# A change to a kernel

A Trainium2 kernel in Tile for eight cores. Each change is traced through the code before it is run; then its result is given, and at the end why.

## The inputs

From the reference program:

~~~python
kernel_name = 'mk_conv_preact_d1_conv_nchw32_a35970'
def setup_float32(seed: int = 0):
    np.random.seed(seed)
    _w = jnp.asarray
    def _rec_inputs():
        import jax
        import jax.numpy as jnp
        _gk = jax.random.key(0)
        x = -0.0002928 + 1 * jax.random.normal(jax.random.fold_in(_gk, 1), (8, 32, 128, 128), jnp.float32)
        return x
    x = _rec_inputs()
    def _L0_conv_setup():
        import jax, jax.numpy as jnp
        import numpy as np
        key = jax.random.key(0)
        k1, k2, k3 = jax.random.split(key, 3)
        x = jax.random.normal(k1, (8, 32, 128, 128), dtype=jnp.float32)
        weight = jax.random.normal(k2, (32, 32, 3, 3), dtype=jnp.float32)
        bias = jax.random.normal(k3, (32,), dtype=jnp.float32)
        return {'x': x, 'weight': weight, 'bias': bias, 'stride': 1, 'padding': 1}
    _L0_conv_all = _L0_conv_setup()
    _L0_conv_in = {k: v for k, v in _L0_conv_all.items() if k in ('weight', 'bias', )}
    del _L0_conv_all
    return {
        "x": x,
        "L0_conv_weight": _L0_conv_in["weight"],
        "L0_conv_bias": _L0_conv_in["bias"],
    }
def setup_inputs():
    return {k: jnp.asarray(v).astype(jnp.bfloat16) for k, v in setup_float32(0).items()}
~~~

## The kernel

This version passes the check below.

~~~python
from concourse import mybir
from concourse.libnrt import (
    PhysicalAddress,
    get_dma_mask_from_physical,
    logical_to_physical_core_id,
)
F32 = mybir.dt.float32
BF16 = mybir.dt.bfloat16
I32 = mybir.dt.int32
ALU = mybir.AluOpType
ACTF = mybir.ActivationFunctionType
ET = mybir.EngineType
CHUNKS = [(0, 6), (6, 11), (11, 16)]
LF, LA, LB = 768, 896, 1472
NEAR, FAR = (4, 5), (2, 3, 6, 7)
def input_shard_spec():
    return {"x": (("core_a", "core_b", "hbm"), None, None, None)}
def kernel(tc, ins, outs):
    nc = tc.nc
    x, w, bias, out = ins["x"], ins["L0_conv_weight"], ins["L0_conv_bias"], outs[0]
    of = out.rearrange("b c (t q i) w -> b t q c (i w)", t=2, q=4)
    xf = x.rearrange("b c (t q i) w -> b t q c (i w)", t=2, q=4)
    v, act, pe = nc.vector, nc.scalar, nc.tensor
    with (
        tc.sbuf_pool(name="sbuf", bufs=1) as pool,
        tc.psum_pool(name="psum", bufs=1) as psum,
        tc.manual_schedule(engines={ET.SP, ET.Activation, ET.DVE, ET.PE, ET.Pool}),
    ):
        def sb(name, shape, dt=F32):
            return pool.tile(shape, dt, name=name)
        x1, x0, y1, y0 = (sb(n, [128, 2048], BF16) for n in ("x1", "x0", "y1", "y0"))
        y0v, y1v, x0v, x1v = (t.rearrange("p (i w) -> p i w", w=128) for t in (y0, y1, x0, x1))
        w4 = sb("w4", [32, 4, 288], BF16)
        bb = sb("bb", [128, 1], BF16)
        bf = sb("bf", [128, 1])
        nc.sync.dma_start(out=x1[:, 0:LA], in_=xf[0, 1, :, :, 0:LA])
        act.dma_start(out=x1[:, LA:LB], in_=xf[0, 1, :, :, LA:LB])
        nc.sync.dma_start(out=x1[:, LB:2048], in_=xf[0, 1, :, :, LB:2048])
        nc.sync.dma_start(out=x0[:, 0:1024], in_=xf[0, 0, :, :, 0:1024])
        it = sb("it", [128, 4, 16, 2], I32)
        ii = sb("ii", [32, 32], I32)
        nc.gpsimd.dma_start(
            out=bb[:], in_=bias.rearrange("(o c u) -> o c u", o=1, u=1).to_broadcast([4, 32, 1])
        )
        nc.gpsimd.iota(it[:], pattern=[[0, 4], [-2, 16], [0, 2]], base=0, channel_multiplier=1)
        nc.gpsimd.iota(ii[:], pattern=[[-1, 32]], base=0, channel_multiplier=1)
        root = nc.sync.partition_id() == 0
        T = [(a * 128, b * 128) for a, b in CHUNKS]
        half = {"l": y1, "t": y0}
        cuts = {
            "f": ("l", [(256, LF)]),
            "g": ("l", [(LF, LB)]),
            "c": ("l", [(LB, 2048)]),
            "h": ("l", [(LF, LB), (LB, 2048)]),
            "t": ("t", T[0:1]),
            "u": ("t", T[1:]),
            "v": ("t", T[1:2]),
            "w": ("t", T[2:]),
        }
        names = {1: "fhtu"} | {r: "fgctu" for r in (4, 5)} | {r: "fgctvw" for r in (2, 3, 6, 7)}
        land = {
            (r, n): sb(f"land_{n}_{r}", [128, cuts[n][1][-1][1] - cuts[n][1][0][0]], BF16)
            for r in names
            for n in names[r]
        }
        edges = sb("edges", [128, 7, 256], BF16)
        groups = [((1,), n) for n in "fh"] + [(NEAR, n) for n in "fgc"] + [((1, *NEAR), n) for n in "tu"]
        groups += [(FAR, n) for n in names[FAR[0]]] + [(tuple(names), "e")]
        with tc.collective(
            replica_groups=[list(range(8))],
            shared_outs=[t[:] for t in land.values()] + [edges[:]],
            sems=len(groups),
        ) as cc:
            nc.gpsimd.dma_start(
                out=w4[:], in_=w.rearrange("o (u c) a b -> o u (c a b)", u=1).to_broadcast([32, 4, 288])
            )
            nc.gpsimd.dma_start(out=x0[:, 1024:2048], in_=xf[0, 0, :, :, 1024:2048])
            eps, warm, red, var, rs = (sb(n, [128, 1]) for n in ("eps", "warm", "red", "var", "rs"))
            gmat = sb("gmat", [128, 128])
            gb = sb("gb", [128, 128], BF16)
            eye = sb("eye", [32, 32], BF16)
            dmx = sb("dmx", [128, 9, 5, 32], BF16)
            xn = sb("xn", [128, 16, 68], BF16)
            zs = sb("zs", [128, 2, 68], BF16)
            sq = sb("sq", [128, 8])
            junk = sb("junk", [128, 1152], BF16)
            junkv = sb("junkv", [128, 1024], BF16)
            dz = sb("dz", [128, 128], BF16)
            v.memset(dz[:], 0.0)
            v.memset(eps[:], 1e-5)
            act.activation(warm[:], eps[:], ACTF.Sqrt)
            v.memset(dmx[:], 0.0)
            v.tensor_scalar(eye[:], ii[:], 0, None, op0=ALU.is_equal)
            v.tensor_scalar(it[:], it[:], 30, None, op0=ALU.bitwise_and)
            itf = it.rearrange("p a b c -> p (a b c)")
            v.tensor_scalar(gb[:], itf, 0, 1.0 / 32768.0, op0=ALU.is_equal, op1=ALU.mult)
            v.tensor_scalar(gmat[:], itf, 0, 1.0 / 32768.0, op0=ALU.is_equal, op1=ALU.mult)
            v.memset(xn[:, :, 66:68], 0.0)
            v.memset(zs[:, :, 66:68], 0.0)
            v.tensor_copy(bf[:], bb[:])
            v.tensor_scalar(y1[:, 256:LF], x1[:, 256:LF], bf[:], None, op0=ALU.add)
            v.tensor_scalar(y1[:, LF:LB], x1[:, LF:LB], bf[:], None, op0=ALU.add)
            v.tensor_scalar(y1[:, LB:2048], x1[:, LB:2048], bf[:], None, op0=ALU.add)
            v.tensor_scalar(y1[:, 0:256], x1[:, 0:256], bf[:], None, op0=ALU.add)
            pw = psum.tile([128, 9, 32], F32, name="pw")
            ps = psum.tile([128, 512], F32, name="ps")
            pd = psum.tile([128, 128], F32, name="pd")
            pst = psum.tile([128, 8], F32, name="pst")
            wv = w4.rearrange("o q (c t) -> o (q c) t", t=9)
            def spin(n):
                for _ in range(n):
                    pe.matmul(pd[:], lhsT=dz[:], rhs=dz[:], start=True, stop=True)
            def wcopy(q, b):
                s = slice(32 * q, 32 * q + 32)
                act.activation(dmx[s, :, b, :], pw[s], ACTF.Copy, scale=1.0 / 256.0)
            def asq(k, src):
                act.activation(junk[:, 0 : src.shape[-1]], src, ACTF.Square, accum_out=sq[:, k : k + 1])
            def vsq(k, src):
                v.scalar_tensor_tensor(
                    junkv[:, 0 : src.shape[-1]], src, 1.0, src, op0=ALU.mult, op1=ALU.mult,
                    accum_out=sq[:, k : k + 1],
                )
            asq(0, x1[:, 0:LA])
            asq(1, x1[:, LA:2048])
            asq(2, x0[:, 1664:2048])
            vsq(3, x0[:, 0:1024])
            vsq(4, x0[:, 1024:1664])
            def sums(lo, hi):
                for n in range(lo, hi):
                    src, k = (x1, x0)[n // 4], 512 * (n % 4)
                    pe.matmul(ps[:], lhsT=gb[:], rhs=src[:, k : k + 512], start=n == 0, stop=n == 7)
            def fold(*ks):
                for k in ks:
                    pe.matmul(pst[:, 0:1], lhsT=gmat[:], rhs=sq[:, k : k + 1], start=k == 0, stop=k == 4)
            spin(24)
            sums(0, 4)
            fold(0)
            sums(4, 6)
            fold(1)
            for t in range(9):
                pe.matmul(pw[:, t, :], lhsT=wv[:, :, t], rhs=eye[:], start=True, stop=True)
            fold(3)
            sums(6, 8)
            fold(2, 4)
            spin(24)
            act.activation(junk[:, 0:512], ps[:], ACTF.Identity, accum_out=red[:])
            wcopy(0, 1)
            wcopy(1, 2)
            v.scalar_tensor_tensor(var[:], red[:], red[:], pst[:, 0:1], op0=ALU.mult, op1=ALU.subtract)
            v.tensor_scalar(var[:], var[:], -1.0, 0.0, op0=ALU.mult, op1=ALU.max)
            act.activation(var[:], var[:], ACTF.Sqrt, bias=eps[:])
            wcopy(2, 3)
            wcopy(3, 4)
            wcopy(3, 0)
            v.tensor_scalar(y0v[:, 0:6, 66:128], x0v[:, 0:6, 66:128], bf[:], None, op0=ALU.add)
            v.reciprocal(rs[:], var[:])
            def norm(dst, src, s=slice(0, 128)):
                v.tensor_scalar(dst, src, red[s], rs[s], op0=ALU.subtract, op1=ALU.mult)
            norm(xn[:, 0:6, 0:66], x1v[:, 0:6, 62:128])
            norm(xn[:, 6:16, 0:66], x1v[:, 6:16, 62:128])
            norm(zs[0:96, :, 0:66], x1v[0:96, 14:16, 62:128], slice(0, 96))
            norm(zs[96:128, :, 0:66], x0v[96:128, 14:16, 62:128], slice(96, 128))
            v.tensor_scalar(y0v[:, 6:16, 66:128], x0v[:, 6:16, 66:128], bf[:], None, op0=ALU.add)
            def dmat(kh, kw):
                return dmx[:, 3 * kh + kw, 1:5, :].rearrange("p q o -> p (q o)")
            def smat(kh, kw):
                return dmx[:, 3 * kh + kw, 0:4, :].rearrange("p q o -> p (q o)")
            def mm(ops):
                for n, (o, l, r) in enumerate(ops):
                    pe.matmul(o, lhsT=l, rhs=r, start=n == 0, stop=n == len(ops) - 1)
            for k, (a, b) in enumerate(CHUNKS):
                pc = psum.tile([128, b - a, 66], F32, name=f"pc{k}")
                ops = []
                for kh in range(3):
                    for kw in range(3):
                        lo = max(a, kh)
                        ops.append((pc[:, lo - a : b - a, :], dmat(kh, kw), xn[:, lo - kh : b - kh, 2 - kw : 68 - kw]))
                if a == 0:
                    for kh in (1, 2):
                        for kw in range(3):
                            ops.append((pc[:, 0:kh, :], smat(kh, kw), zs[:, 2 - kh : 2, 2 - kw : 68 - kw]))
                mm(ops)
                v.scalar_tensor_tensor(
                    y0v[:, a:b, 0:66], pc[:], bf[:], x0v[:, a:b, 0:66], op0=ALU.add, op1=ALU.add
                )
                if k == 0:
                    pb = psum.tile([32, 2, 66], F32, name="pb")
                    mm(
                        [
                            (pb[:, 0:kh, :], dmx[96:128, 3 * kh + kw, 0, :], xn[96:128, 16 - kh : 16, 2 - kw : 68 - kw])
                            for kh in (2, 1)
                            for kw in range(3)
                        ]
                    )
                    v.scalar_tensor_tensor(
                        y1v[0:32, 0:2, 0:66], pb[:], bf[0:32], x1v[0:32, 0:2, 0:66], op0=ALU.add, op1=ALU.add
                    )
            sem = dict(zip(groups, cc.sems))
            sem = {(r, n): s for (p, n), s in sem.items() for r in p}
            for arm in tc.SwitchCoreId([ET.Pool], n=256):
                rank = arm.logical % 8
                base = arm.logical - rank
                phys = [logical_to_physical_core_id(base + r, arm.node_id_4, trn_type="TRN2") for r in range(8)]
                masks = [get_dma_mask_from_physical(p, phys[0]) for p in phys]
                dst = PhysicalAddress.from_phys(phys[0], node_id=arm.node_id_4)
                def send(o, i, s):
                    cc.remote_dma(
                        o, i, remote_sem=s, pid=dst.pnc, routing_id=dst.rid, dma_engine_mask=masks[rank]
                    )
                if rank:
                    for n in names[rank]:
                        h, pieces = cuts[n]
                        for a, b in pieces:
                            o = pieces[0][0]
                            send(land[rank, n][:, a - o : b - o], half[h][:, a:b], sem[rank, n])
                        if n == "t":
                            send(edges[:, rank - 1, :], y1[:, 0:256], sem[rank, "e"])
                else:
                    cc.wait_entry_barrier(synchronizes=[land[1, "f"][:]])
                    for p, n in groups:
                        sends = 1 if n == "e" else len(cuts[n][1])
                        cc.wait_inc(
                            sem[p[0], n],
                            sum(masks[r].bit_count() for r in p) * sends,
                            acquire=[edges[:]] if n == "e" else [land[r, n][:] for r in p],
                        )
        groot = nc.gpsimd.partition_id() == 0
        queue = {"s": (nc.sync, root), "g": (nc.gpsimd, groot)}
        own = {n: (half[h], 1 if h == "l" else 0, p[0][0], p[-1][1]) for n, (h, p) in cuts.items()}
        own["e"] = (y1, 1, 0, 256)
        eo = out.rearrange("b c (t q i) w -> t q (b c) (i w)", t=2, q=4)
        def store(q, r, n):
            eng, cond = queue[q]
            if r == "E":
                i = int(n)
                eng.dma_start(
                    out=eo[1, i, 32:256, 0:256].rearrange("(b c) f -> c b f", c=32),
                    in_=edges[32 * i : 32 * i + 32],
                    cond=cond,
                )
                return
            src, t, lo, hi = own[n]
            r = int(r)
            eng.dma_start(
                out=of[r, t, :, :, lo:hi], in_=land[r, n][:] if r else src[:, lo:hi], cond=cond
            )
        plan = {
            "s": "0f 0g 1f 4f 1h 4g 5g 4c 2g 6g 0t 0e 2c 6c 1t 4t 0v 0w 2t 6t E0 E1 2v 6v 5u 3w 6w 7w",
            "g": "0c 5f 2f 3f 6f 7f 5c 3g 7g 3c 7c 5t 3t 7t E2 E3 4u 1u 3v 7v 2w",
        }
        lists = {q: s.split() for q, s in plan.items()}
        for n in range(max(map(len, lists.values()))):
            for q, todo in lists.items():
                if n < len(todo):
                    store(q, *todo[n])
~~~

## The check

Each version is built for the chip and then run in the instruction-level simulator with its race detector on. The run must end, and the outputs must be finite and agree with the reference within bounds. A version can fail by a data race, a semaphore race, a deadlock, NaN or inf, wrong values, a read of memory that it has not written, or a refusal by the build. The simulator fills memory that was never written with NaN and refuses most reads of bytes that still belong to an earlier tile. Tile gives a tile its slot at its first write; tiles of one tag take their slots in the order in which the code first writes them, while other ready work may be reordered; a deadlock over slots is found when the kernel is built. The race detector takes semaphore waits and drains, with what follows from them, as order. Queue order serves between TensorE's matmuls and transposes, except in the row-tile case below; on another engine it does not order a compute instruction's write after an earlier compute instruction's read, whatever the distance. It also counts as data races, when nothing orders them, two engines on one PSUM bank and 32-partition quadrant, reads included; two matmuls from different row tiles of one tiling mode into one bank and quadrant; and two Pool instructions in which different Q7 cores both read or both write the same 16 partitions, the cores being counted from each operand's start partition. A wait on an engine's compute instruction covers its earlier compute instructions. Most reads of SBUF or PSUM bytes last written under another tensor's name are refused, padding included.

## Change 1, to the kernel above

~~~diff
--- before.py
+++ after.py
@@ -18,8 +18,8 @@
 def kernel(tc, ins, outs):
     nc = tc.nc
     x, w, bias, out = ins["x"], ins["L0_conv_weight"], ins["L0_conv_bias"], outs[0]
-    of = out.rearrange("b c (t q i) w -> b t q c (i w)", t=2, q=4)
-    xf = x.rearrange("b c (t q i) w -> b t q c (i w)", t=2, q=4)
+    of = out.rearrange("b c (t q i) w -> b t c q (i w)", t=2, q=4)
+    xf = x.rearrange("b c (t q i) w -> b t c q (i w)", t=2, q=4)
     v, act, pe = nc.vector, nc.scalar, nc.tensor
     with (
         tc.sbuf_pool(name="sbuf", bufs=1) as pool,
@@ -30,20 +30,24 @@
             return pool.tile(shape, dt, name=name)
         x1, x0, y1, y0 = (sb(n, [128, 2048], BF16) for n in ("x1", "x0", "y1", "y0"))
         y0v, y1v, x0v, x1v = (t.rearrange("p (i w) -> p i w", w=128) for t in (y0, y1, x0, x1))
-        w4 = sb("w4", [32, 4, 288], BF16)
+        wsb = sb("wsb", [32, 288], BF16)
         bb = sb("bb", [128, 1], BF16)
         bf = sb("bf", [128, 1])
         nc.sync.dma_start(out=x1[:, 0:LA], in_=xf[0, 1, :, :, 0:LA])
         act.dma_start(out=x1[:, LA:LB], in_=xf[0, 1, :, :, LA:LB])
         nc.sync.dma_start(out=x1[:, LB:2048], in_=xf[0, 1, :, :, LB:2048])
         nc.sync.dma_start(out=x0[:, 0:1024], in_=xf[0, 0, :, :, 0:1024])
-        it = sb("it", [128, 4, 16, 2], I32)
-        ii = sb("ii", [32, 32], I32)
+        ig = sb("ig", [128, 16], I32)
+        iq = sb("iq", [128, 4], I32)
+        ii = sb("ii", [32, 32, 4], I32)
+        ik = sb("ik", [128, 128], I32)
         nc.gpsimd.dma_start(
-            out=bb[:], in_=bias.rearrange("(o c u) -> o c u", o=1, u=1).to_broadcast([4, 32, 1])
+            out=bb[:], in_=bias.rearrange("(c o u) -> c o u", o=1, u=1).to_broadcast([32, 4, 1])
         )
-        nc.gpsimd.iota(it[:], pattern=[[0, 4], [-2, 16], [0, 2]], base=0, channel_multiplier=1)
-        nc.gpsimd.iota(ii[:], pattern=[[-1, 32]], base=0, channel_multiplier=1)
+        nc.gpsimd.iota(ig[:], pattern=[[-8, 16]], base=0, channel_multiplier=1)
+        nc.gpsimd.iota(iq[:], pattern=[[-1, 4]], base=4, channel_multiplier=1)
+        nc.gpsimd.iota(ii[:], pattern=[[-1, 32], [0, 4]], base=0, channel_multiplier=1)
+        nc.gpsimd.iota(ik[:], pattern=[[-1, 128]], base=0, channel_multiplier=1)
         root = nc.sync.partition_id() == 0
         T = [(a * 128, b * 128) for a, b in CHUNKS]
         half = {"l": y1, "t": y0}
@@ -71,17 +75,19 @@
             shared_outs=[t[:] for t in land.values()] + [edges[:]],
             sems=len(groups),
         ) as cc:
-            nc.gpsimd.dma_start(
-                out=w4[:], in_=w.rearrange("o (u c) a b -> o u (c a b)", u=1).to_broadcast([32, 4, 288])
-            )
+            nc.gpsimd.dma_start(out=wsb[:], in_=w.rearrange("o c a b -> o (c a b)"))
             nc.gpsimd.dma_start(out=x0[:, 1024:2048], in_=xf[0, 0, :, :, 1024:2048])
             eps, warm, red, var, rs = (sb(n, [128, 1]) for n in ("eps", "warm", "red", "var", "rs"))
             gmat = sb("gmat", [128, 128])
             gb = sb("gb", [128, 128], BF16)
-            eye = sb("eye", [32, 32], BF16)
-            dmx = sb("dmx", [128, 9, 5, 32], BF16)
+            rep = sb("rep", [32, 32, 4], BF16)
+            wt = sb("wt", [32, 9, 32], BF16)
+            up, wrap = (sb(n, [128, 128], BF16) for n in ("up", "wrap"))
+            dm = sb("dm", [128, 9, 32, 4], BF16)
             xn = sb("xn", [128, 16, 68], BF16)
-            zs = sb("zs", [128, 2, 68], BF16)
+            zs, z2 = (sb(n, [128, 2, 68], BF16) for n in ("zs", "z2"))
+            qm = sb("qm", [128, 4])
+            m0, m3, n3, rs0 = (sb(n, [128, 1]) for n in ("m0", "m3", "n3", "rs0"))
             sq = sb("sq", [128, 8])
             junk = sb("junk", [128, 1152], BF16)
             junkv = sb("junkv", [128, 1024], BF16)
@@ -89,14 +95,22 @@
             v.memset(dz[:], 0.0)
             v.memset(eps[:], 1e-5)
             act.activation(warm[:], eps[:], ACTF.Sqrt)
-            v.memset(dmx[:], 0.0)
-            v.tensor_scalar(eye[:], ii[:], 0, None, op0=ALU.is_equal)
-            v.tensor_scalar(it[:], it[:], 30, None, op0=ALU.bitwise_and)
-            itf = it.rearrange("p a b c -> p (a b c)")
-            v.tensor_scalar(gb[:], itf, 0, 1.0 / 32768.0, op0=ALU.is_equal, op1=ALU.mult)
-            v.tensor_scalar(gmat[:], itf, 0, 1.0 / 32768.0, op0=ALU.is_equal, op1=ALU.mult)
+            v.tensor_scalar(rep[:], ii[:], 0, None, op0=ALU.is_equal)
+            v.tensor_scalar(ig[:], ig[:], 3, None, op0=ALU.arith_shift_right)
+            v.tensor_scalar(iq[:], iq[:], 3, None, op0=ALU.bitwise_and)
+            ig8 = ig.rearrange("p (g u) -> p g u", u=1).to_broadcast([128, 16, 8])
+            for g in (gb, gmat):
+                g8 = g.rearrange("p (g u) -> p g u", u=8)
+                v.tensor_scalar(g8, ig8, 0, 1.0 / 32768.0, op0=ALU.is_equal, op1=ALU.mult)
+            v.tensor_scalar(qm[:], iq[:], 0, 1.0 / 256.0, op0=ALU.is_equal, op1=ALU.mult)
+            v.tensor_scalar(m0[:], iq[:, 0:1], 0, None, op0=ALU.is_equal)
+            v.tensor_scalar(m3[:], iq[:, 3:4], 0, None, op0=ALU.is_equal)
+            v.tensor_scalar(n3[:], iq[:, 3:4], 0, None, op0=ALU.not_equal)
+            v.tensor_scalar(up[:], ik[:], -1, n3[:], op0=ALU.is_equal, op1=ALU.mult)
+            v.tensor_scalar(wrap[:], ik[:], 3, m3[:], op0=ALU.is_equal, op1=ALU.mult)
             v.memset(xn[:, :, 66:68], 0.0)
             v.memset(zs[:, :, 66:68], 0.0)
+            v.memset(z2[:, :, 66:68], 0.0)
             v.tensor_copy(bf[:], bb[:])
             v.tensor_scalar(y1[:, 256:LF], x1[:, 256:LF], bf[:], None, op0=ALU.add)
             v.tensor_scalar(y1[:, LF:LB], x1[:, LF:LB], bf[:], None, op0=ALU.add)
@@ -104,15 +118,17 @@
             v.tensor_scalar(y1[:, 0:256], x1[:, 0:256], bf[:], None, op0=ALU.add)
             pw = psum.tile([128, 9, 32], F32, name="pw")
             ps = psum.tile([128, 512], F32, name="ps")
-            pd = psum.tile([128, 128], F32, name="pd")
-            pst = psum.tile([128, 8], F32, name="pst")
-            wv = w4.rearrange("o q (c t) -> o (q c) t", t=9)
+            pa = psum.tile([128, 416], F32, name="pa")
+            pq = psum.tile([128, 272], F32, name="pq")
+            pd, pst = pa[:, 0:128], pq[:, 264:272]
+            pt = pa[0:32, 128:416].rearrange("c (t o) -> c t o", t=9)
+            pz = pq[:, 0:264].rearrange("p (k a b) -> p k a b", k=2, a=2)
+            wv = wsb.rearrange("o (c t) -> o c t", t=9)
             def spin(n):
                 for _ in range(n):
-                    pe.matmul(pd[:], lhsT=dz[:], rhs=dz[:], start=True, stop=True)
-            def wcopy(q, b):
-                s = slice(32 * q, 32 * q + 32)
-                act.activation(dmx[s, :, b, :], pw[s], ACTF.Copy, scale=1.0 / 256.0)
+                    pe.matmul(pd, lhsT=dz[:], rhs=dz[:], start=True, stop=True)
+            def wcopy(j):
+                act.activation(dm[:, :, :, j], pw[:], ACTF.Copy, scale=qm[:, j : j + 1])
             def asq(k, src):
                 act.activation(junk[:, 0 : src.shape[-1]], src, ACTF.Square, accum_out=sq[:, k : k + 1])
             def vsq(k, src):
@@ -122,9 +138,11 @@
                 )
             asq(0, x1[:, 0:LA])
             asq(1, x1[:, LA:2048])
+            act.activation(wt[:], pt, ACTF.Copy)
             asq(2, x0[:, 1664:2048])
             vsq(3, x0[:, 0:1024])
             vsq(4, x0[:, 1024:1664])
+            v.tensor_scalar(dm[:, :, :, 2], pw[:], qm[:, 2:3], None, op0=ALU.mult)
             def sums(lo, hi):
                 for n in range(lo, hi):
                     src, k = (x1, x0)[n // 4], 512 * (n % 4)
@@ -134,37 +152,37 @@
                     pe.matmul(pst[:, 0:1], lhsT=gmat[:], rhs=sq[:, k : k + 1], start=k == 0, stop=k == 4)
             spin(24)
             sums(0, 4)
+            for t in range(9):
+                pe.matmul(pt[:, t, :], lhsT=wv[:, :, t], rhs=rep[:, :, 0], start=True, stop=True)
             fold(0)
             sums(4, 6)
-            fold(1)
-            for t in range(9):
-                pe.matmul(pw[:, t, :], lhsT=wv[:, :, t], rhs=eye[:], start=True, stop=True)
-            fold(3)
+            fold(1, 3)
+            pe.matmul(pw[:], lhsT=rep.rearrange("c a b -> c (a b)"), rhs=wt[:], start=True, stop=True)
             sums(6, 8)
+            pe.matmul(pz[:, 0], lhsT=up[:], rhs=x1v[:, 14:16, 62:128], start=True, stop=False)
+            pe.matmul(pz[:, 0], lhsT=wrap[:], rhs=x0v[:, 14:16, 62:128], start=False, stop=True)
+            pe.matmul(pz[:, 1], lhsT=wrap[:], rhs=x1v[:, 14:16, 62:128], start=True, stop=True)
             fold(2, 4)
             spin(24)
             act.activation(junk[:, 0:512], ps[:], ACTF.Identity, accum_out=red[:])
-            wcopy(0, 1)
-            wcopy(1, 2)
+            wcopy(0)
             v.scalar_tensor_tensor(var[:], red[:], red[:], pst[:, 0:1], op0=ALU.mult, op1=ALU.subtract)
             v.tensor_scalar(var[:], var[:], -1.0, 0.0, op0=ALU.mult, op1=ALU.max)
             act.activation(var[:], var[:], ACTF.Sqrt, bias=eps[:])
-            wcopy(2, 3)
-            wcopy(3, 4)
-            wcopy(3, 0)
+            wcopy(1)
+            wcopy(3)
             v.tensor_scalar(y0v[:, 0:6, 66:128], x0v[:, 0:6, 66:128], bf[:], None, op0=ALU.add)
             v.reciprocal(rs[:], var[:])
-            def norm(dst, src, s=slice(0, 128)):
-                v.tensor_scalar(dst, src, red[s], rs[s], op0=ALU.subtract, op1=ALU.mult)
+            def norm(dst, src, scale=rs):
+                v.tensor_scalar(dst, src, red[:], scale[:], op0=ALU.subtract, op1=ALU.mult)
             norm(xn[:, 0:6, 0:66], x1v[:, 0:6, 62:128])
             norm(xn[:, 6:16, 0:66], x1v[:, 6:16, 62:128])
-            norm(zs[0:96, :, 0:66], x1v[0:96, 14:16, 62:128], slice(0, 96))
-            norm(zs[96:128, :, 0:66], x0v[96:128, 14:16, 62:128], slice(96, 128))
+            norm(zs[:, :, 0:66], pz[:, 0])
+            v.tensor_scalar(rs0[:], rs[:], m0[:], None, op0=ALU.mult)
+            norm(z2[:, :, 0:66], pz[:, 1], rs0)
             v.tensor_scalar(y0v[:, 6:16, 66:128], x0v[:, 6:16, 66:128], bf[:], None, op0=ALU.add)
             def dmat(kh, kw):
-                return dmx[:, 3 * kh + kw, 1:5, :].rearrange("p q o -> p (q o)")
-            def smat(kh, kw):
-                return dmx[:, 3 * kh + kw, 0:4, :].rearrange("p q o -> p (q o)")
+                return dm[:, 3 * kh + kw].rearrange("p o q -> p (o q)")
             def mm(ops):
                 for n, (o, l, r) in enumerate(ops):
                     pe.matmul(o, lhsT=l, rhs=r, start=n == 0, stop=n == len(ops) - 1)
@@ -178,22 +196,22 @@
                 if a == 0:
                     for kh in (1, 2):
                         for kw in range(3):
-                            ops.append((pc[:, 0:kh, :], smat(kh, kw), zs[:, 2 - kh : 2, 2 - kw : 68 - kw]))
+                            ops.append((pc[:, 0:kh, :], dmat(kh, kw), zs[:, 2 - kh : 2, 2 - kw : 68 - kw]))
                 mm(ops)
                 v.scalar_tensor_tensor(
                     y0v[:, a:b, 0:66], pc[:], bf[:], x0v[:, a:b, 0:66], op0=ALU.add, op1=ALU.add
                 )
                 if k == 0:
-                    pb = psum.tile([32, 2, 66], F32, name="pb")
+                    pb = psum.tile([128, 2, 66], F32, name="pb")
                     mm(
                         [
-                            (pb[:, 0:kh, :], dmx[96:128, 3 * kh + kw, 0, :], xn[96:128, 16 - kh : 16, 2 - kw : 68 - kw])
+                            (pb[:, 0:kh, :], dmat(kh, kw), z2[:, 2 - kh : 2, 2 - kw : 68 - kw])
                             for kh in (2, 1)
                             for kw in range(3)
                         ]
                     )
                     v.scalar_tensor_tensor(
-                        y1v[0:32, 0:2, 0:66], pb[:], bf[0:32], x1v[0:32, 0:2, 0:66], op0=ALU.add, op1=ALU.add
+                        y1v[:, 0:2, 0:66], pb[:], bf[:], x1v[:, 0:2, 0:66], op0=ALU.add, op1=ALU.add
                     )
             sem = dict(zip(groups, cc.sems))
             sem = {(r, n): s for (p, n), s in sem.items() for r in p}
@@ -235,7 +253,7 @@
                 i = int(n)
                 eng.dma_start(
                     out=eo[1, i, 32:256, 0:256].rearrange("(b c) f -> c b f", c=32),
-                    in_=edges[32 * i : 32 * i + 32],
+                    in_=edges[i:128:4],
                     cond=cond,
                 )
                 return
~~~

### Trace

1. The diff, in order.
- `of`, `xf`: q and c swap, so partition p = 4c+q instead of 32q+c.
- `w4` [32,4,288] becomes `wsb` [32,288]; the bias broadcast becomes [32,4,1].
- Iotas: `it` goes; `ig` [128,16], `iq` [128,4], `ik` [128,128] arrive; `ii` becomes [32,32,4].
- Weight load: one plain DMA.
- Tiles: `eye` and `dmx` go; `rep`, `wt`, `up`, `wrap`, `dm`, `z2`, `qm`, `m0`, `m3`, `n3`, `rs0` arrive.
- Mask code on DVE is rewritten; one memset on `z2` is added.
- PSUM: `pd` and `pst` become slices of `pa` [128,416] and `pq` [128,272], shared with `pt` and `pz`.
- `wcopy(j)` now writes `dm[:, :, :, j]`; a new ACT copy writes `wt`, and a new DVE op writes `dm[..., 2]`.
- PE: nine matmuls into `pt`, one into `pw`, three into `pz`, placed among the folds.
- `norm` works on full partitions; `zs` and `z2` come from `pz`; `smat` goes; `pb` becomes [128,2,66]; the edge store reads `edges[i:128:4]`.
- No semaphore of the collective is touched.

2. Layout and masks. `ig` holds p-8g; `>> 3` gives 0 exactly for p in 8g..8g+7. With p = 4c+q, that is two channels times four q. The old mask `(p-2g) & 30` also chose two channels, over four q. For p=0, g=1 the value is -8, shifted to -1, not 0. For p=127, g=15 it is 7, shifted to 0. The group mask is right. `iq` holds p+4-j; `& 3` is 0 exactly when q=j: p=5, j=1 gives 8, hence 0.

3. Shift matrices. `up` is 1 where p-m = -1 and p's q is not 3, so out[m] = in[m-1] within one channel. `wrap` is 1 where p-m = 3 and p's q is 3, so m has q=0 and out[m] = in[m+3]. The halo for q=0 comes from `x0` of q=3, and for q>0 from `x1` of q-1. `pz[:, 1]` carries `x1` of q=3 to q=0, and `rs0 = rs*m0` zeroes the other partitions. The geometry of halo and edge is right.

4. PSUM space. `pa` takes 416*4 = 1664 bytes and `pq` 272*4 = 1088, each under 2048. Banks: `pw`, `ps`, `pa`, `pq`, `pc0`, `pc1`, `pc2`, `pb` make eight, the same count as before. They fit.

5. `wt`: who writes `pt` before it is read? The program order is:
`asq(1, x1[:, LA:2048])`
`act.activation(wt[:], pt, ACTF.Copy)`
`asq(2, x0[:, 1664:2048])`
The writers `pe.matmul(pt[:, t, :], ...)` stand lower, after `spin(24)` and `sums(0, 4)`. The view `pt` is columns 128..415 of `pa`. The first writer of any part of `pa` is `pe.matmul(pd, ...)` in `spin`, also lower, and it covers columns 0..127 only. At the activation `pa` has no write in its history, so no read-after-write edge can lead from the nine matmuls back to it. The access history would instead make those matmuls wait, as later writes, on this earlier read.

6. Could the manual schedule reverse that? The block lists every engine and no printed line adds a dependency from the `pt` matmuls to the copy. ACT has only the two squares ahead of it. The dependency tracking takes accesses in the order in which the code makes them, and a slot comes at the first write. In the earlier version each consumer, such as `wcopy` reading `pw`, follows its matmuls in the code, so nothing printed relies on a consumer-first order. The read is therefore of memory never written, whatever the timing.

7. The same question for `pw`. `v.tensor_scalar(dm[:, :, :, 2], pw[:], qm[:, 2:3], ...)` follows `vsq(4, ...)`; the only write, `pe.matmul(pw[:], lhsT=rep.rearrange(...), rhs=wt[:], ...)`, comes later. This is a second read before its first write. The later `wcopy` reads of `pw` do follow it.

8. `pst` and `pz` share the bank of `pq`. `fold(0)` starts the group on column 264, and `fold(1, 3)` adds. Then `pe.matmul(pz[:, 0], lhsT=up[:], ..., start=True)` and the `start=True` matmul on `pz[:, 1]` write the same bank on all four quadrants. Per the Trainium skill's page on PSUM, a first matmul clears the written bits of the whole 2 KiB bank on the quadrants that it writes. The bit of column 264 is clear when `fold(2, 4)` runs with start false at k=2, so fold 2 overwrites and fold 4 adds. The squares of k = 0, 1, 3 (896+1152+1024 = 3072 of 4096 columns) are lost. The variance falls to about a quarter, and the normalised values come out near twice too large. This is a certain fault on its own.

9. Does the clear also hurt `pz` itself? `pz[:, 0]` is started, then added to by the `wrap` matmul at once, before the start on `pz[:, 1]`. Its data survive. `pd` and `pt` in `pa` hold only single start/stop matmuls, so clears there lose nothing.

10. Operands. The `pt` matmul has K=32, M=32, with output at partition 0. The `pw` matmul takes `rep` as [32,128] and `wt` as [32,288], with 288 output columns, under 512. In `norm(zs..., pz[:, 0])` one tensor input is in PSUM, with [128,1] scalars in SBUF, which is legal for DVE. The full-partition `norm` removes the old writes to partition slices without leaving rows of `zs` unset; columns 66:68 of `z2` get their memset.

11. Conv and stores. `dmat` gives columns ordered (o q), matching p = 4c+q; row p is nonzero only at its own q through `qm`. `pb` over 128 partitions adds zero outside q=0, so `y1v[:, 0:2, 0:66]` gets bias plus residual there. `edges[i:128:4]` picks the 32 channels of q=i, and dim 0 steps whole partitions. These close.

12. Weighing. Two faults are certain: reads of `pt` and `pw` ahead of any write (steps 5 to 7), and the lost partial sums in `pst` (step 8). The `pt` read comes right after the second ACT square, long before the variance exists, so it is met first. It may show as a refused read or as NaN from the filled memory; the read of unwritten memory is the cause. The forecast is a failure by reading memory never written, with the fault of step 8 behind it if that order were somehow mended.

Verdict before the run: it reads memory that it has not written, or goes out of bounds (chance of passing: 3 in 100).

### Result

The version read memory that it had not written, or went out of bounds.

~~~text
concourse.bass_interp.WorkerFailure: Worker process crashed during simulation: 1 (exit code 1), 2 (exit code 1), 3 (exit code 1), 4 (exit code 1), 5 (exit code 1), 6 (exit code 1), 7 (exit code 1), 8 (exit code 1)
Worker 1 raised RuntimeError: Attempt to read data for psum tensor pa_216 (id: 3) accessed memory that's uninitialized
(The other workers' errors are in this exception's `raised`, and on stderr.)
~~~

## Trying a fix

Step 5 found it: `pa_216` is the tile `pa`, and `pt`, its columns 128 to 415, is read into `wt` before any matmul writes it. Steps 7 and 8 found two further faults, in `pw` and `pst`, and the patch mends all three by reordering: each reader follows its writer, and `fold(2, 4)` closes its group before `pz` is started.

~~~diff
--- before.py
+++ after.py
@@ -139,9 +139,6 @@
             asq(0, x1[:, 0:LA])
             asq(1, x1[:, LA:2048])
-            act.activation(wt[:], pt, ACTF.Copy)
-            asq(2, x0[:, 1664:2048])
             vsq(3, x0[:, 0:1024])
             vsq(4, x0[:, 1024:1664])
-            v.tensor_scalar(dm[:, :, :, 2], pw[:], qm[:, 2:3], None, op0=ALU.mult)
             def sums(lo, hi):
                 for n in range(lo, hi):
@@ -155,13 +152,16 @@
             for t in range(9):
                 pe.matmul(pt[:, t, :], lhsT=wv[:, :, t], rhs=rep[:, :, 0], start=True, stop=True)
+            act.activation(wt[:], pt, ACTF.Copy)
+            asq(2, x0[:, 1664:2048])
             fold(0)
             sums(4, 6)
             fold(1, 3)
             pe.matmul(pw[:], lhsT=rep.rearrange("c a b -> c (a b)"), rhs=wt[:], start=True, stop=True)
+            v.tensor_scalar(dm[:, :, :, 2], pw[:], qm[:, 2:3], None, op0=ALU.mult)
             sums(6, 8)
+            fold(2, 4)
             pe.matmul(pz[:, 0], lhsT=up[:], rhs=x1v[:, 14:16, 62:128], start=True, stop=False)
             pe.matmul(pz[:, 0], lhsT=wrap[:], rhs=x0v[:, 14:16, 62:128], start=False, stop=True)
             pe.matmul(pz[:, 1], lhsT=wrap[:], rhs=x1v[:, 14:16, 62:128], start=True, stop=True)
-            fold(2, 4)
             spin(24)
             act.activation(junk[:, 0:512], ps[:], ACTF.Identity, accum_out=red[:])
~~~

Both reads now follow their matmuls, and the order on ACT and DVE stays as it was. The five folds finish before a start in `pz` clears the bank's bits, and that clear keeps the data of column 264. No tile or bank is added. What remains is risk that the first fault hid: `pw` is read by two engines, which Tile should serialise, matmuls of 32 and 128 rows share `pa`, and the strided edge store has not run yet. Chance of passing: 84 in 100.

The patched version passed the check.

The run passes, so the unwritten read of `pa` is gone. Because the hunks ran together, it proves neither the `pw` move nor the `fold(2, 4)` move alone, and the patched version was not run on a chip. The patch cures the fault and keeps the whole change. It gives up the chance for the `pz` matmuls to run before the last squares are folded. Placing all three `pz` matmuls ahead of `fold(0)` would also keep the group in `pst` whole.

## Why change 1 failed

The rule that decides is the check's refusal of a read of unwritten memory; that dependencies follow the order of the code comes from how Tile tracks accesses. Before the change, `wcopy`, the sole reader of `pw`, stood below its matmuls, and `pst` had a tile and bank of its own.

A chip would be harmed too (not run): the Trainium skill's PSUM page says that contents persist from whatever kernel ran before, or read 0.0 in a fresh process. `wt` would hold those instead of this run's weights. `pw` is built from `wt`, and so is `dm` but for `dm[:, :, :, 2]`, which is itself taken from `pw` before any write.

The trace in hindsight. The forecast was right. Step 5 decided it, with the missing write in the history of `pa`.

Step 6 is false in "ACT has only the two squares ahead of it": the `act.dma_start` into `x1` and `act.activation(warm[:], eps[:], ACTF.Sqrt)` also come first. None of them writes `pt`, so the finding stands.

The first result settles only the `pt` read. The `pw` read of step 7 and the lost sums of step 8 were not reported; for step 8, 896 + 1152 + 1024 = 3072 of 4096 recounts correctly, and it rests on the PSUM page's bank-wide clear. The patched version has neither: the `pw` read is moved down, and the group in `pst` ends before the first start in `pz`, though both still share the bank of `pq`.

To carry over. When consumers and producers on different engines are rearranged in Tile code, check that each PSUM read stands after the matmul that writes those very columns. When an open accumulation is folded into a shared bank, look for another `start=True` in that bank, on the quadrants that it uses, between its first matmul and its last.
